# A change to a kernel

A Trainium2 kernel in Tile for eight cores. Each change is traced through the code before it is run; then its result is given, and at the end why.

## The inputs

From the reference program:

~~~python
kernel_name = 'mk_adj_resnorm_d2_adj_128_1c81bb'
~~~

The reference program's inputs, by name, type and shape, before any split over the cores:

~~~text
x: bfloat16 [2708, 128]
adj: bfloat16 [2708, 2708]
L0_gnn_msg_w: bfloat16 [128, 256]
L0_gnn_msg_b: bfloat16 [128]
L0_gnn_upd_w: bfloat16 [128, 256]
L0_gnn_upd_b: bfloat16 [128]
L0_gnn_ln_w: bfloat16 [128]
L0_gnn_ln_b: bfloat16 [128]
L1_gnn_Wq: bfloat16 [128, 128]
L1_gnn_bq: bfloat16 [128]
L1_gnn_Wk: bfloat16 [128, 128]
L1_gnn_bk: bfloat16 [128]
L1_gnn_Wv: bfloat16 [128, 128]
L1_gnn_bv: bfloat16 [128]
L1_gnn_Ws: bfloat16 [128, 128]
L1_gnn_bs: bfloat16 [128]
L1_gnn_Wb: bfloat16 [384, 1]
~~~

## The kernel

This version passes the check below. Parts that the changes do not touch are left out, as marked.

~~~python
import contextlib
import numpy as np
import ml_dtypes
import concourse.bass as bass
import concourse.tile as tile
from concourse import mybir
BF = mybir.dt.bfloat16
F32 = mybir.dt.float32
U16 = mybir.dt.uint16
I16 = mybir.dt.int16
I32 = mybir.dt.int32
U8 = mybir.dt.uint8
A = mybir.AluOpType
AX = mybir.AxisListType
ACT = mybir.ActivationFunctionType
N = 2708
D = 128
NC = 8
R = 339
P = 113
T = 3
LAST = N - R
# ... lines 23 to 25 left out
NSEG = 16
K = 24
NE = 8
E = NE * 128
ECAP = 1020
LMAX = 60.0
H, C = 4, 32
def input_shard_spec():
    return {}
def kernel(tc, ins, outs):
# ... lines 36 to 49 left out
    cparts = dict(
        ident=np.eye(128, dtype=f),
# ... lines 52 to 57 left out
        headsel=(pp[:, None] // C == np.arange(H)[None, :]).astype(f),
# ... lines 59 to 67 left out
    with contextlib.ExitStack() as es:
        cpool = es.enter_context(tc.sbuf_pool(name="cpool", bufs=1))
        wk = es.enter_context(tc.sbuf_pool(name="wk", bufs=2))
# ... lines 71 to 73 left out
        def small():
            return ps_s.tile([128, 512], F32, name="ps_small")
        def big():
            return ps_b.tile([128, 512], F32, name="ps_big")
        def acc():
            return ps_a.tile([128, 512], F32, name="ps_acc")
# ... lines 80 to 83 left out
        ones = cpool.tile([1, 128], BF, name="ones")
# ... lines 85 to 97 left out
        adjt = [a[0:P] for a in adjb]
# ... lines 99 to 115 left out
        nc.sync.dma_start(out=adjt[1][:, 0:8 * SEG], in_=adj_v[:, 1, 0:8 * SEG])
        nc.sync.dma_start(out=own[:], in_=own_d[bass.ds(pid, 1), :, :].rearrange("o p t -> (o p) t"))
        nc.sync.dma_start(out=xall[:, 2:7], in_=x[2 * R:7 * R, :].rearrange("(s p t) c -> p s t c", s=5, t=T))
        nc.sync.dma_start(out=adjt[1][:, 8 * SEG:N], in_=adj_v[:, 1, 8 * SEG:N])
        nc.sync.dma_start(out=xall[:, 7], in_=x[LAST:N, :].rearrange("(p t) c -> p t c", t=T))
        nc.sync.dma_start(out=xo[:], in_=x[bass.ds(base, R), :].rearrange("(p t) c -> p t c", t=T))
        nc.sync.dma_start(out=adjt[2][:], in_=adj_v[:, 2, :])
# ... lines 123 to 125 left out
        for i, n in enumerate(["L0_gnn_msg_b", "L0_gnn_upd_b", "L1_gnn_bq", "L1_gnn_bs", "L1_gnn_bk", "L1_gnn_bv"]):
            nc.sync.dma_start(out=brow[:, i], in_=ins[n][:].unsqueeze(0))
        nc.sync.dma_start(out=bcol[:, 0:1], in_=ins["L1_gnn_bk"][:].unsqueeze(1))
        nc.sync.dma_start(out=bcol[:, 1:2], in_=ins["L1_gnn_bv"][:].rearrange("(h c) -> c h", h=H).unsqueeze(2))
        nc.sync.dma_start(out=bcol[:, 2:3], in_=ins["L1_gnn_bq"][:].unsqueeze(1))
# ... lines 131 to 138 left out
        trii1 = cv["trii"][:, P - 1:P]
        ident, headsel = cv["ident"], cv["headsel"]
        steps = []
        def at(when, fn, *args):
            steps.append((when, len(steps), fn, args))
        def emit():
            for _, _, fn, args in sorted(steps, key=lambda e: e[:2]):
                fn(*args)
            steps.clear()
        V, S, G, PE = nc.vector, nc.scalar, nc.gpsimd, nc.tensor
        def lnorm_stats(src, name):
            st = wk.tile([P, nc.vector.BN_STATS_DIM], F32, name=name + "_st")
            mv = wk.tile([P, nc.vector.BN_AGGR_DIM], F32, name=name + "_mv")
            rs = wk.tile([P, 1], F32, name=name + "_rs")
            nc.vector.bn_stats(out=st[:], in_=src)
            nc.vector.bn_aggr(out=mv[:], in_=st[:])
# ... lines 155 to 166 stand in the diff
        MTa = [cpool.tile([128, NE, P], BF, name=f"MTa{t}") for t in range(T)]
        idxl = [cpool.tile([128, NE * 8], U16, name=f"idxl{t}") for t in range(T)]
        aii = [cpool.tile([P, 1], F32, name=f"aii{t}") for t in range(T)]
        dia = [cpool.tile([P, P], BF, name=f"dia{t}") for t in range(T)]
        W = 3 * K + 3
        tab = [cpool.tile([P, W], BF, name=f"tab{t}") for t in range(T)]
        rid = cpool.tile([P, 1], F32, name="rid")
        nc.gpsimd.iota(rid[:], pattern=[[0, 1]], base=1, channel_multiplier=1, allow_small_or_imprecise_dtypes=True)
        for t in range(T):
            nc.gpsimd.tensor_copy(out=tab[t][:, 3 * K + 2:3 * K + 3], in_=rid[:])
        cand = [cpool.tile([P, NSEG * 8], F32, name=f"cand{t}") for t in range(T)]
        deg = cpool.tile([P, T], F32, name="deg")
        ncap = cpool.tile([P, T], F32, name="ncap")
        sel = [cpool.tile([128, NE, 3], BF, name=f"sel{t}") for t in range(T)]
        selb = [cpool.tile([128, NE, W], BF, name=f"selb{t}") for t in range(T)]
        top = [cpool.tile([P, K], F32, name=f"top{t}") for t in range(T)]
        def halves(a, ty):
            return a[:].bitcast(ty).rearrange("p (k two) -> p k two", two=2)
        def key_copy(t, c0, c1, eng=S):
            (S.copy if eng is S else eng.tensor_copy)(out=halves(key[t], BF)[:, c0:c1, 1], in_=adjt[t][:, c0:c1])
        def seg_max(t, s):
            V.max(out=cand[t][:, 8 * s:8 * s + 8], in_=key[t][:, s * SEG:min(N, (s + 1) * SEG)])
        cnd = [cpool.tile([P, NSEG * 8], F32, name=f"cnd{t}") for t in range(T)]
        off = [cpool.tile([P, 2], F32, name=f"off{t}") for t in range(T)]
        dist = [cpool.tile([P, E], BF, name=f"dist{t}") for t in range(2)]
        po_t, kb_t, ohk_t, prod_t, rhs_t, pi_t, pq_t = {}, {}, {}, {}, {}, {}, {}
        def edge_chain(t, w):
            val = halves(top[t], BF)[:, :, 1]
            def c_cnd():
                V.scalar_tensor_tensor(out=cnd[t][:], in0=halves(cand[t], U16)[:, :, 0], scalar=own[:, t:t + 1], in1=cand[t][:], op0=A.not_equal, op1=A.mult)
# ... lines 197 to 200 left out
            def c_deg():
                vj = wk.tile([P, K], F32, name="vj")
                V.tensor_scalar(out=vj[:], in0=val, scalar1=0.0, scalar2=0.0, op0=A.is_gt, op1=A.add, accum_out=deg[:, t:t + 1])
            def c_pre():
                degb = wk.tile([P, 1], BF, name="degb")
                V.tensor_copy(out=degb[:], in_=deg[:, t:t + 1])
                po = po_t[t] = small()
# ... lines 208 to 223 left out
            def c_sel(h):
                pq = big()
# ... lines 226 to 246 left out
            def c_rhs():
                rhs2 = rhs_t[t] = wk.tile([128, 2, NE, 8], BF, name="rhs2")
                V.tensor_tensor(out=rhs2[:], in0=sel[t][:, :, 0:2].rearrange("p i b -> p b i").unsqueeze(3).to_broadcast([128, 2, NE, 8]),
                                in1=cv["maskg2"].rearrange("p (b g) -> p b g", b=2).unsqueeze(2).to_broadcast([128, 2, NE, 8]), op=A.mult)
            def c_idx():
                pi = small()
                for b in range(2):
                    PE.matmul(pi[:, 0:NE * 8], lhsT=cv["r16"], rhs=rhs_t[t][:, b].rearrange("p a b -> p (a b)"), start=(b == 0), stop=(b == 1))
                V.tensor_copy(out=idxl[t][:], in_=pi[:, 0:NE * 8])
# ... lines 256 to 278 left out
            at(w + 9.2, lambda: G.indirect_copy(G0[t][:, 0:ECAP], dT[:], idxl[t][:], True))
        def mt_build(t, h):
            pt = big()[:].bitcast(BF)
            for i in range(4):
                PE.transpose(pt[:, i * 114:i * 114 + P], M[t][:, (4 * h + i) * 128:(4 * h + i + 1) * 128], ident[0:P, 0:P])
            S.copy(out=MT[t][:, 4 * h:4 * h + 4], in_=pt[:, 0:4 * 114].rearrange("k (s p) -> k s p", s=4)[:, :, 0:P])
        def mta_build(t, eng, h0, h1):
            eng.tensor_tensor(out=MTa[t][:, h0:h1], in0=MT[t][:, h0:h1], in1=sel[t][:, h0:h1, 2].unsqueeze(2).to_broadcast([128, h1 - h0, P]), op=A.mult)
        def diagonal(t):
            cdj = wk.tile([P, NSEG * 8], F32, name="cdj")
# ... lines 289 to 317 stand in the diff
        aggT = cpool.tile([128, T, P], BF, name="aggT")
        x1 = cpool.tile([P, T, D], BF, name="x1")
        xb = cpool.tile([P, T, D], F32, name="xb")
        dT = cpool.tile([128, COLS], BF, name="dT")
        wT = cpool.tile([128, 4, 128], BF, name="wT")
        wvp = cpool.tile([128, 128], BF, name="wvp")
        bvp = cpool.tile([1, 128], BF, name="bvp")
        xoT = cpool.tile([128, R], BF, name="xoT")
        s_sb = cpool.tile([P, T, D], BF, name="s_sb")
        gd = cpool.tile([P, T, D], BF, name="gd")
        def weights(w):
            pw = small()[:].bitcast(BF)
            for i in range(2):
                PE.transpose(pw[:, i * 128:(i + 1) * 128], wmu[:, w, i * 128:(i + 1) * 128], ident)
            S.copy(out=wT[:, 2 * w:2 * w + 2].rearrange("p a b -> p (a b)"), in_=pw[:, 0:256])
        def own_xT():
            px = small()[:].bitcast(BF)
            for t in range(T):
                PE.transpose(px[:, t * 114:t * 114 + P], xo[:, t, :], ident[0:P, 0:P])
            S.copy(out=xoT[:].rearrange("k (t p) -> k t p", t=T), in_=px[:, 0:342].rearrange("k (t p) -> k t p", t=T)[:, :, 0:P])
        def own_s():
            psx = small()
            for t in range(T):
                o = psx[0:P, t * D:(t + 1) * D]
                PE.matmul(o, lhsT=xoT[:, t * P:(t + 1) * P], rhs=wT[:, 0], start=True, stop=False)
                PE.matmul(o, lhsT=ones[:, 0:P], rhs=brow[:, 0], start=False, stop=True)
            S.copy(out=s_sb[:].rearrange("p t d -> p (t d)"), in_=psx[0:P, 0:T * D])
        def own_d_msg():
            psd = small()
            for t in range(T):
                o = psd[0:P, t * D:(t + 1) * D]
                PE.matmul(o, lhsT=xoT[:, t * P:(t + 1) * P], rhs=wT[:, 0], start=True, stop=False)
                PE.matmul(o, lhsT=ones[:, 0:P], rhs=brow[:, 0], start=False, stop=False)
                PE.matmul(o, lhsT=xoT[:, t * P:(t + 1) * P], rhs=wT[:, 1], start=False, stop=True)
            S.activation(out=gd[:].rearrange("p t d -> p (t d)"), in_=psd[0:P, 0:T * D], func=ACT.Gelu)
        xt_t = {}
        def d_xT(s):
            pt = big()[:].bitcast(BF)
# ... lines 356 to 359 left out
        def d_rows(s, h):
            pd = big()
# ... lines 362 to 364 left out
        def w_prep():
            G.tensor_copy(out=wvp[:].rearrange("k (c h) -> k c h", h=H), in_=w1[:, 2].rearrange("k (h c) -> k c h", h=H))
            G.tensor_copy(out=bvp[:].rearrange("k (c h) -> k c h", h=H), in_=brow[:, 5].rearrange("k (h c) -> k c h", h=H))
        def x_bias():
# ... lines 369 to 374 left out
        def l0_msg(t, h):
            msg = pm_t[t, h] = wk.tile([128, 4, D], BF, name=f"msg{h}")
            pm = big()
            for i in range(4):
                j = 4 * h + i
                o = pm[:, i * D:(i + 1) * D]
                PE.matmul(o, lhsT=M[t][:, j * 128:(j + 1) * 128], rhs=s_sb[:, t], start=True, stop=False)
                PE.matmul(o, lhsT=G0[t][:, j * 128:(j + 1) * 128], rhs=ident, start=False, stop=True)
            S.activation(out=msg[:].rearrange("p a b -> p (a b)"), in_=pm[:], func=ACT.Gelu)
        def l0_agg(t, h):
            for i in range(4):
                PE.matmul(pa_t[t][:, 0:P], lhsT=pm_t[t, h][:, i], rhs=MTa[t][:, 4 * h + i], start=False, stop=(h == 1 and i == 3))
            if h == 1:
                S.copy(out=aggT[:, t], in_=pa_t[t][:, 0:P])
        h_t = [cpool.tile([P, D], F32, name=f"h{t}") for t in range(T)]
        st_t = {}
        def u_gelu(t):
            pu = small()
            o = pu[0:P, 0:D]
            PE.matmul(o, lhsT=xoT[:, t * P:(t + 1) * P], rhs=wT[:, 2], start=True, stop=False)
            PE.matmul(o, lhsT=ones[:, 0:P], rhs=brow[:, 1], start=False, stop=False)
            PE.matmul(o, lhsT=aggT[:, t], rhs=wT[:, 3], start=False, stop=True)
            S.activation(out=h_t[t][:], in_=o, func=ACT.Gelu)
        def u_add(t):
            V.tensor_tensor(out=h_t[t][:], in0=h_t[t][:], in1=xo[:, t], op=A.add)
        def u_stats(t, n):
            st = st_t[t, n] = wk.tile([P, V.BN_STATS_DIM], F32, name=f"st{n}")
            V.bn_stats(out=st[:], in_=h_t[t][:])
        def u_aggr(t, n):
            mv = st_t[t, n, "mv"] = wk.tile([P, V.BN_AGGR_DIM], F32, name=f"mv{n}")
            V.bn_aggr(out=mv[:], in_=st_t[t, n][:])
        def u_rstd(t, n):
            rs = st_t[t, n, "rs"] = wk.tile([P, 1], F32, name=f"rs{n}")
            G.tensor_scalar(out=rs[:], in0=st_t[t, n, "mv"][:, 1:2], scalar1=1e-5, scalar2=None, op0=A.add)
            G.tensor_tensor(out=rs[:], in0=rs[:], in1=pexp[0:P], op=A.pow)
        def u_ln1a(t):
            V.scalar_tensor_tensor(out=h_t[t][:], in0=h_t[t][:], scalar=st_t[t, 0, "mv"][:, 0:1], in1=bc[:, 0], op0=A.subtract, op1=A.mult)
        def u_ln1b(t):
            V.scalar_tensor_tensor(out=h_t[t][:], in0=h_t[t][:], scalar=st_t[t, 0, "rs"][:], in1=xb[:, t], op0=A.mult, op1=A.add)
        def u_ln2(t):
            V.tensor_scalar(out=x1[:, t], in0=h_t[t][:], scalar1=st_t[t, 1, "mv"][:, 0:1], scalar2=st_t[t, 1, "rs"][:], op0=A.subtract, op1=A.mult)
# ... lines 416 to 422 stand in the diff
            at(w + .9, l0_msg, t, 1)
            at(w + 1.7, l0_agg, t, 0)
            at(w + 2.3, l0_agg, t, 1)
# ... lines 426 to 432 stand in the diff
        pvd = cpool.tile([P, T, D + H], BF, name="pvd")
        zb = cpool.tile([P, T], F32, name="zb")
        xrh = cpool.tile([P, T, D], F32, name="xrh")
        xs = cpool.tile([P, T, D], F32, name="xs")
        wa = cpool.tile([P, D], F32, name="wa")
        wb = cpool.tile([P, D], F32, name="wb")
# ... lines 439 to 445 stand in the diff
        nb = cpool.tile([128, 4], BF, name="nb")
        nn = cpool.tile([H, 4], F32, name="nn")
        ex = cpool.tile([H, 4], F32, name="ex")
        V.memset(ex[:, 0:2], 0.125)
        V.memset(ex[:, 2:4], 0.5)
        lab = [cpool.tile([128, D], F32, name=f"lab{i}") for i in range(2)]
        labb = [cpool.tile([128, D], BF, name=f"labb{i}") for i in range(2)]
        lna = cpool.tile([128, 2], F32, name="lna")
        def lb_gram():
            pw = small()
            for i in range(2):
                PE.matmul(pw[:, i * D:(i + 1) * D], lhsT=w1[:, i], rhs=w1[:, i], start=True, stop=True)
            for i in range(2):
                S.copy(out=lab[i][:], in_=pw[:, i * D:(i + 1) * D])
        def lb_mask():
            blk = headsel.unsqueeze(2).to_broadcast([128, H, C])
            for i in range(2):
                G.tensor_tensor(out=labb[i][:].rearrange("p (h c) -> p h c", h=H), in0=lab[i][:].rearrange("p (h c) -> p h c", h=H), in1=blk, op=A.mult)
                b = bcol[:, 2 - 2 * i:3 - 2 * i]
                G.tensor_tensor(out=nb[:, 2 + i:3 + i], in0=b, in1=b, op=A.mult)
        def lb_square():
            pw = small()
            for i in range(2):
                PE.matmul(pw[:, i * D:(i + 1) * D], lhsT=labb[i][:], rhs=labb[i][:], start=True, stop=True)
            for i in range(2):
                S.activation(out=lab[i][:], in_=pw[:, i * D:(i + 1) * D], func=ACT.Square, accum_out=lna[:, i:i + 1])
            S.copy(out=nb[:, 0:2], in_=lna[:])
        def lb_norm():
            pw = small()
            PE.matmul(pw[0:H, 0:4], lhsT=headsel, rhs=nb[:], start=True, stop=True)
            S.copy(out=nn[:], in_=pw[0:H, 0:4])
        def lb_bound():
            G.tensor_tensor(out=nn[:], in0=nn[:], in1=ex[:], op=A.pow)
            G.tensor_scalar(out=nn[:, 0:2], in0=nn[:, 0:2], scalar1=float(np.sqrt(D)), scalar2=None, op0=A.mult)
            G.tensor_tensor(out=nn[:, 0:2], in0=nn[:, 0:2], in1=nn[:, 2:4], op=A.add)
            G.tensor_tensor(out=nn[:, 0:1], in0=nn[:, 0:1], in1=nn[:, 1:2], op=A.mult)
# ... lines 482 to 497 stand in the diff
            nc.vector.tensor_copy(out=blk[:], in_=headsel.unsqueeze(1).to_broadcast([128, C, H]))
            mean = sp.tile([128, 128], F32, name="sl_mean")
            nc.vector.memset(mean[:], 1.0 / D)
            cols = sp.tile([128, 8], BF, name="sl_cols")
            for i, n in enumerate(["L0_gnn_msg_b", "L0_gnn_upd_b", "L0_gnn_ln_w", "L0_gnn_ln_b", "L1_gnn_bq", "L1_gnn_bk", "L1_gnn_bv", "L1_gnn_bs"]):
                nc.sync.dma_start(out=cols[:, i:i + 1], in_=ins[n][:].unsqueeze(1))
            wbc = sp.tile([128, 3], BF, name="sl_wbc")
            nc.sync.dma_start(out=wbc[:], in_=ins["L1_gnn_Wb"][:, :].rearrange("(a k) o -> k (a o)", a=3))
            cf = sp.tile([128, 8], F32, name="sl_cf")
            nc.vector.tensor_copy(out=cf[:], in_=cols[:])
            gw = sp.tile([128, 2], F32, name="sl_gw")
            nc.vector.tensor_tensor(out=gw[:, 0:1], in0=wbc[:, 0:1], in1=wbc[:, 2:3], op=A.add)
            nc.vector.tensor_tensor(out=gw[:, 1:2], in0=wbc[:, 1:2], in1=wbc[:, 2:3], op=A.subtract)
            x1t, ab, dn = adjb
            kT, vT = keyb[0][:].bitcast(BF)[:, 0:N], keyb[0][:].bitcast(BF)[:, N:2 * N]
# ... lines 513 to 518 left out
            nc.vector.tensor_copy(out=dn[:, 0:7 * R], in_=dT[:, 0:7 * R])
            nc.vector.tensor_copy(out=dn[:, 7 * R:N], in_=dT[:, 7 * R + DUP:COLS])
            def col_norm(dst, src, tmp):
                pn = small()
                nc.tensor.matmul(pn[:, 0:1], lhsT=mean[:], rhs=src, start=True, stop=True)
                V.tensor_tensor(out=tmp[:, 0:1], in0=src, in1=pn[:, 0:1], op=A.subtract)
                V.tensor_tensor(out=tmp[:, 1:2], in0=tmp[:, 0:1], in1=tmp[:, 0:1], op=A.mult)
                nc.tensor.matmul(pn[:, 1:2], lhsT=mean[:], rhs=tmp[:, 1:2], start=True, stop=True)
                V.tensor_scalar(out=tmp[:, 1:2], in0=pn[:, 1:2], scalar1=1e-5, scalar2=None, op0=A.add)
                nc.gpsimd.tensor_tensor(out=tmp[:, 1:2], in0=tmp[:, 1:2], in1=pexp[:], op=A.pow)
                V.tensor_tensor(out=dst, in0=tmp[:, 0:1], in1=tmp[:, 1:2], op=A.mult)
            with tc.For_i(0, N, 1) as i:
                nc.sync.dma_start(out=ab[:], in_=adj[bass.ds(i, 1), :].rearrange("o c -> (o c)").partition_broadcast(128))
                nc.sync.dma_start(out=xc[:], in_=x[bass.ds(i, 1), :].rearrange("o c -> c o"))
                pu = small()
                nc.tensor.matmul(pu[:, 0:1], lhsT=wT[:, 0], rhs=xc[:], start=True, stop=True)
                V.tensor_tensor(out=cs[:, 0:1], in0=pu[:, 0:1], in1=cf[:, 0:1], op=A.add)
# ... lines 536 to 544 left out
                V.tensor_tensor(out=cs[:, 3:4], in0=cs[:, 3:4], in1=xc[:], op=A.add)
                col_norm(x1t[:, bass.ds(i, 1)], cs[:, 3:4], cs[:, 4:6])
            for c0 in range(0, N, 512):
                c1 = min(N, c0 + 512)
                for j, (dst, w) in enumerate(((kT, w1[:, 1]), (vT, wvp[:]))):
                    pk = big()
                    nc.tensor.matmul(pk[:, 0:c1 - c0], lhsT=w, rhs=x1t[:, c0:c1], start=True, stop=True)
                    V.tensor_scalar(out=dst[:, c0:c1], in0=pk[:, 0:c1 - c0], scalar1=bcf[:, j:j + 1], scalar2=None, op0=A.add)
            with tc.For_i(0, N, 1) as i:
                nc.sync.dma_start(out=ab[:], in_=adj[bass.ds(i, 1), :].rearrange("o c -> (o c)").partition_broadcast(128))
                V.tensor_copy(out=xc[:], in_=x1t[:, bass.ds(i, 1)])
                pu = small()
                nc.tensor.matmul(pu[:, 0:1], lhsT=w1[:, 0], rhs=xc[:], start=True, stop=True)
                nc.tensor.matmul(pu[:, 1:2], lhsT=w1[:, 3], rhs=xc[:], start=True, stop=True)
                V.tensor_scalar(out=cs[:, 0:1], in0=pu[:, 0:1], scalar1=cf[:, 4:5], scalar2=float(1.0 / np.sqrt(np.float32(C))), op0=A.add, op1=A.mult)
                V.tensor_tensor(out=cs[:, 1:2], in0=pu[:, 1:2], in1=cf[:, 7:8], op=A.add)
                V.tensor_scalar(out=qb[:], in0=blk[:].rearrange("p c h -> p (c h)"), scalar1=cs[:, 0:1], scalar2=None, op0=A.mult)
                V.tensor_scalar(out=big_b[:], in0=ab[:], scalar1=0.0, scalar2=-1e30, op0=A.is_equal, op1=A.mult)
                for c0 in range(0, N, 512):
                    c1 = min(N, c0 + 512)
                    pk = big()
                    nc.tensor.matmul(pk[:, 0:c1 - c0], lhsT=qb[:], rhs=kT[:, c0:c1], start=True, stop=True)
                    V.tensor_tensor(out=big_a[:, c0:c1], in0=pk[:, 0:c1 - c0], in1=big_b[:, c0:c1], op=A.add)
                V.tensor_reduce(out=cs[:, 2:3], in_=big_a[:], axis=AX.X, op=A.max)
                V.tensor_scalar(out=big_a[:], in0=big_a[:], scalar1=cs[:, 2:3], scalar2=None, op0=A.subtract)
                nc.scalar.activation(out=big_a[:], in_=big_a[:], func=ACT.Exp)
                V.scalar_tensor_tensor(out=big_b[:], in0=ab[:], scalar=0.0, in1=big_a[:], op0=A.not_equal, op1=A.mult, accum_out=cs[:, 3:4])
                V.scalar_tensor_tensor(out=big_a[:], in0=big_b[:], scalar=1.0, in1=vT[:], op0=A.mult, op1=A.mult, accum_out=cs[:, 4:5])
                V.tensor_scalar(out=cs[:, 3:4], in0=cs[:, 3:4], scalar1=1e-30, scalar2=None, op0=A.max)
                V.reciprocal(out=cs[:, 3:4], in_=cs[:, 3:4])
                V.tensor_tensor(out=cs[:, 4:5], in0=cs[:, 4:5], in1=cs[:, 3:4], op=A.mult)
                V.tensor_tensor(out=cs[:, 5:6], in0=cs[:, 4:5], in1=gw[:, 0:1], op=A.mult)
                V.scalar_tensor_tensor(out=cs[:, 5:6], in0=cs[:, 1:2], scalar=gw[:, 1:2], in1=cs[:, 5:6], op0=A.mult, op1=A.add)
                nc.tensor.matmul(pu[:, 2:3], lhsT=mean[:], rhs=cs[:, 5:6], start=True, stop=True)
                nc.scalar.activation(out=cs[:, 7:8], in_=pu[:, 2:3], func=ACT.Tanh, scale=0.5 * D)
                V.tensor_scalar(out=cs[:, 7:8], in0=cs[:, 7:8], scalar1=0.5, scalar2=0.5, op0=A.mult, op1=A.add)
                V.tensor_tensor(out=cs[:, 8:9], in0=cs[:, 1:2], in1=cs[:, 4:5], op=A.subtract)
                V.tensor_scalar(out=cs[:, 8:9], in0=cs[:, 8:9], scalar1=cs[:, 7:8], scalar2=cs[:, 4:5], op0=A.mult, op1=A.add)
# ... lines 583 to 663 stand in the diff
            G.tensor_copy(out=bcf[:], in_=bcol[:, 0:2])
        dum = cpool.tile([1, 1], F32, name="dum")
        V.memset(dum[:], 0.0)
        at(11.0, lambda: S.activation(out=dum[:], in_=dum[:], func=ACT.Gelu))
        at(12.0, weights, 0)
        at(12.3, weights, 1)
        for i, w in enumerate((12.7, 13.3, 14.0)):
            at(w, key_copy, 0, *CH[i])
        at(15.6, key_copy, 1, 0, 8 * SEG, S)
        at(17.5, key_copy, 1, 8 * SEG, N, G)
        at(20.5, key_copy, 2, 0, 8 * SEG, G)
# ... lines 675 to 754 stand in the diff
~~~

## The check

Each version is built for the chip and then run in the instruction-level simulator with its race detector on. The run must end, and the outputs must be finite and agree with the reference within bounds. A version can fail by a data race, a semaphore race, a deadlock, NaN or inf, wrong values, a read of memory that it has not written, or a refusal by the build. The simulator fills memory that was never written with NaN and refuses most reads of bytes that still belong to an earlier tile. Tile gives a tile its slot at its first write; tiles of one tag take their slots in the order in which the code first writes them, while other ready work may be reordered; a deadlock over slots is found when the kernel is built. The race detector takes semaphore waits and drains, with what follows from them, as order. Queue order serves between TensorE's matmuls and transposes, except in the row-tile case below; on another engine it does not order a compute instruction's write after an earlier compute instruction's read, whatever the distance. It also counts as data races, when nothing orders them, two engines on one PSUM bank and 32-partition quadrant, reads included; two matmuls from different row tiles of one tiling mode into one bank and quadrant; and two Pool instructions in which different Q7 cores both read or both write the same 16 partitions, the cores being counted from each operand's start partition. A wait on an engine's compute instruction covers its earlier compute instructions. Most reads of SBUF or PSUM bytes last written under another tensor's name are refused, padding included.

## Change 1, to the kernel above

~~~diff
--- before.py
+++ after.py
@@ -155,12 +155,10 @@
             nc.gpsimd.tensor_scalar(out=rs[:], in0=mv[:, 1:2], scalar1=1e-5, scalar2=None, op0=A.add)
             nc.gpsimd.tensor_tensor(out=rs[:], in0=rs[:], in1=pexp[0:P], op=A.pow)
             return mv, rs
-        fc = cpool.tile([P, T, 6], F32, name="fc")
         fj = cpool.tile([P, N], BF, name="fj")
         cneg = cpool.tile([128, 2], F32, name="cneg")
         nc.vector.memset(cneg[:, 1:2], -LMAX)
-        x1T = cpool.tile([128, T, P + 1], BF, name="x1T")
-        nc.vector.memset(x1T[:, :, P:P + 1], 0.0)
+        x1T = cpool.tile([128, T, P], BF, name="x1T")
         lflag = cpool.tile([H, 1], BF, name="lflag")
         M = [cpool.tile([P, E], BF, name=f"M{t}") for t in range(T)]
         MT = [cpool.tile([128, NE, P], BF, name=f"MT{t}") for t in range(T)]
@@ -289,29 +287,30 @@
             V.scalar_tensor_tensor(out=cdj[:], in0=halves(cand[t], U16)[:, :, 0], scalar=own[:, t:t + 1], in1=halves(cand[t], BF)[:, :, 1],
                                    op0=A.is_equal, op1=A.mult, accum_out=aii[t][:])
             S.mul(out=dia[t][:], in_=ident[0:P, 0:P], mul=aii[t][:])
-        fn = cpool.tile([P, T, 4], F32, name="fn")
+        NF = T * (4 + 3)
+        fl = cpool.tile([P, NF + 2 * T], F32, name="fl")
+        flb = cpool.tile([P, NF + 2 * T], BF, name="flb")
+        fs = cpool.tile([1, 2], F32, name="fs")
         def negatives(t, i):
-            S.activation(out=fj[:, 0:N // 4], in_=adjt[t][:, i * (N // 4):(i + 1) * (N // 4)], func=ACT.Relu, scale=-1.0, accum_out=fn[:, t, i:i + 1])
+            S.activation(out=fj[:, 0:N // 4], in_=adjt[t][:, i * (N // 4):(i + 1) * (N // 4)], func=ACT.Relu, scale=-1.0, accum_out=fl[:, 4 * t + i:4 * t + i + 1])
         def row_flags(t):
             cval = halves(cand[t], BF)[:, :, 1]
-            g = fc[:, t]
-            S.activation(out=fj[:, 0:NSEG], in_=cval[:, 7::8], func=ACT.Sign, accum_out=g[:, 0:1])
-            S.activation(out=fj[:, 0:NSEG * 8], in_=cval, func=ACT.Sign, accum_out=g[:, 1:2])
-            S.activation(out=g[:, 4:5], in_=aii[t][:], func=ACT.Sign)
-            S.activation(out=g[:, 3:4], in_=off[t][:, 1:2], func=ACT.Relu, scale=-1.0, bias=ncap[:, t:t + 1])
+            o = 4 * T + 3 * t
+            S.activation(out=fj[:, 0:NSEG], in_=cval[:, 7::8], func=ACT.Sign, accum_out=fl[:, o:o + 1])
+            S.activation(out=fj[:, 0:NSEG * 8], in_=cval, func=ACT.Sign, accum_out=fl[:, o + 1:o + 2])
+            S.activation(out=fl[:, o + 2:o + 3], in_=off[t][:, 1:2], func=ACT.Relu, scale=-1.0, bias=ncap[:, t:t + 1])
+            S.activation(out=fl[:, NF + t:NF + t + 1], in_=aii[t][:], func=ACT.Sign)
         def edge_caps():
             G.tensor_scalar(out=ncap[:], in0=deg[:], scalar1=-2.0 * ECAP, scalar2=None, op0=A.add)
-        def add_flags():
-            add = lambda o, a, b: G.tensor_tensor(out=o, in0=a, in1=b, op=A.add)
-            add(fn[:, :, 0:2], fn[:, :, 0:2], fn[:, :, 2:4])
-            add(fc[:, :, 2], fn[:, :, 0], fn[:, :, 1])
-            add(fc[:, :, 4], fc[:, :, 4], deg[:])
-            G.tensor_tensor(out=fc[:, :, 1], in0=fc[:, :, 1], in1=fc[:, :, 4], op=A.subtract)
-            add(fc[:, :, 0:2], fc[:, :, 0:2], fc[:, :, 2:4])
-            add(fc[:, :, 0], fc[:, :, 0], fc[:, :, 1])
-            add(fc[:, 0, 0:1], fc[:, 0, 0:1], fc[:, 1, 0:1])
-            add(fc[:, 0, 0:1], fc[:, 0, 0:1], fc[:, 2, 0:1])
-            S.activation(out=x1T[0:P, T - 1, P:P + 1], in_=fc[:, 0, 0:1], func=ACT.Sign)
+        def core_flag():
+            S.copy(out=fl[:, NF + T:NF + 2 * T], in_=deg[:])
+            S.activation(out=flb[:, 0:4 * T], in_=fl[:, 0:4 * T], func=ACT.Sign)
+            S.copy(out=flb[:, 4 * T:NF + 2 * T], in_=fl[:, 4 * T:NF + 2 * T])
+            pf = small()
+            PE.matmul(pf[0:1, 0:NF + 2 * T], lhsT=trii1[0:P], rhs=flb[:], start=True, stop=True)
+            S.activation(out=fj[0:1, 0:2 * T], in_=pf[0:1, NF:NF + 2 * T], func=ACT.Copy, scale=-1.0, accum_out=fs[:, 0:1])
+            S.activation(out=fj[0:1, 0:NF], in_=pf[0:1, 0:NF], func=ACT.Copy, accum_out=fs[:, 1:2])
+            S.activation(out=yo[0:1, 0, D:D + 1], in_=fs[:, 1:2], func=ACT.Sign, bias=fs[:, 0:1])
         G0 = [cpool.tile([128, E], BF, name=f"G0_{t}") for t in range(T)]
         for t in range(T):
             nc.vector.memset(G0[t][:, ECAP:E], 0.0)
@@ -416,7 +415,7 @@
         def u_out(t):
             pt = small()[:].bitcast(BF)
             PE.transpose(pt[:, 0:P], x1[:, t], ident[0:P, 0:P])
-            V.tensor_copy(out=x1T[:, t, 0:P], in_=pt[:, 0:P])
+            V.tensor_copy(out=x1T[:, t], in_=pt[:, 0:P])
         def layer0(t, w, u, r1, r2):
             at(w, l0_own, t)
             at(w + .1, l0_msg, t, 0)
@@ -426,7 +425,7 @@
             for when, fn_, a in ((u, u_gelu, ()), (u + .8, u_add, ()), (u + 1.1, u_stats, (0,)), (u + 1.45, u_aggr, (0,)), (r1, u_rstd, (0,)), (u + 1.75, u_ln1a, ()),
                                  (r1 + 1.0, u_ln1b, ()), (r1 + 1.4, u_stats, (1,)), (r1 + 1.75, u_aggr, (1,)), (r2, u_rstd, (1,)), (r2 + .9, u_ln2, ()), (r2 + 1.3, u_out, ())):
                 at(when, fn_, t, *a)
-        xg = cpool.tile([128, T, NC, P + 1], BF, name="xg")
+        xg = cpool.tile([128, T, NC, P], BF, name="xg")
         q = cpool.tile([P, T, D], BF, name="q")
         kvo = cpool.tile([P, T, 2 * D], BF, name="kvo")
         lii = cpool.tile([P, T, H], F32, name="lii")
@@ -439,7 +438,8 @@
         bcf = cpool.tile([128, 2], F32, name="bcf")
         kv = cpool.tile([128, COLS], F32, name="kv")
         kvb = kv[:].bitcast(BF).rearrange("k (s p t two) -> k s p t two", s=NC, t=T, two=2)
-        yo = cpool.tile([P, T, D], BF, name="yo")
+        yo = cpool.tile([P, T, D + 1], BF, name="yo")
+        V.memset(yo[:, :, D:D + 1], 0.0)
         G1 = [cpool.tile([128, E], F32, name=f"G1_{t}") for t in range(T)]
         for t in range(T):
             nc.vector.memset(G1[t][:, ECAP:E], 0.0)
@@ -482,16 +482,14 @@
         def lb_flag():
             S.activation(out=nn[:, 1:2], in_=nn[:, 0:1], func=ACT.Relu, bias=cneg[0:H, 1:2], scale=float(1.1 / np.sqrt(C)))
             S.activation(out=lflag[:], in_=nn[:, 1:2], func=ACT.Sign)
+        ff = cpool.tile([1, 2], F32, name="ff")
+        fi = cpool.tile([1, 1], I32, name="fi")
         def flag_count():
             pf = small()
-            nc.tensor.matmul(pf[0:1, 0:T * NC], lhsT=trii1, rhs=xg[:, :, :, P], start=True, stop=True)
-            nc.tensor.matmul(pf[0:1, T * NC:T * NC + 1], lhsT=trii1[0:H], rhs=lflag[:], start=True, stop=True)
-            ff = cpool.tile([1, 2], F32, name="ff")
-            fi = cpool.tile([1, 1], I32, name="fi")
-            fjj = cpool.tile([1, T * NC + 1], F32, name="fjj")
-            nc.scalar.activation(out=fjj[:], in_=pf[0:1, 0:T * NC + 1], func=ACT.Copy, accum_out=ff[:, 0:1])
-            nc.gpsimd.tensor_copy(out=fi[:], in_=ff[:, 0:1])
-            return fi
+            PE.matmul(pf[0:1, 0:NC], lhsT=trii1[0:P], rhs=yg[:, 0, :, D], start=True, stop=True)
+            PE.matmul(pf[0:1, NC:NC + 1], lhsT=trii1[0:H], rhs=lflag[:], start=True, stop=True)
+            S.activation(out=fj[0:1, 0:NC + 1], in_=pf[0:1, 0:NC + 1], func=ACT.Copy, accum_out=ff[:, 0:1])
+            G.tensor_copy(out=fi[:], in_=ff[:, 0:1])
         def dense_path():
             sp = cpool
             blk = sp.tile([128, C, H], F32, name="sl_blk")
@@ -583,81 +581,112 @@
                 V.tensor_tensor(out=cs[:, 8:9], in0=cs[:, 8:9], in1=xc[:], op=A.add)
                 col_norm(cb[:, 1:2], cs[:, 8:9], cs[:, 9:11])
                 nc.sync.dma_start(out=out[bass.ds(i, 1), :].rearrange("o c -> c o"), in_=cb[:, 1:2])
-        def own_rows(t):
+        def own_proj(t):
             pq = small()
             for i, (w, b) in enumerate(((w1[:, 0], brow[:, 2]), (w1[:, 1], brow[:, 4]), (wvp[:], bvp[:]), (w1[:, 3], brow[:, 3]))):
                 o = pq[0:P, i * D:(i + 1) * D]
-                nc.tensor.matmul(o, lhsT=x1T[:, t, 0:P], rhs=w, start=True, stop=False)
-                nc.tensor.matmul(o, lhsT=ones[:, 0:P], rhs=b, start=False, stop=True)
-            nc.scalar.mul(out=q[:, t], in_=pq[0:P, 0:D], mul=float(1.0 / np.sqrt(np.float32(C))))
-            nc.scalar.copy(out=kvo[:, t], in_=pq[0:P, D:3 * D])
-            nc.scalar.mul(out=xrh[:, t], in_=pq[0:P, 3 * D:4 * D], mul=0.5)
-            nc.gpsimd.tensor_tensor(out=xs[:, t], in0=xrh[:, t], in1=x1[:, t], op=A.add)
+                PE.matmul(o, lhsT=x1T[:, t], rhs=w, start=True, stop=False)
+                PE.matmul(o, lhsT=ones[:, 0:P], rhs=b, start=False, stop=True)
+            S.mul(out=q[:, t], in_=pq[0:P, 0:D], mul=float(1.0 / np.sqrt(np.float32(C))))
+            S.copy(out=kvo[:, t], in_=pq[0:P, D:3 * D])
+            S.mul(out=xrh[:, t], in_=pq[0:P, 3 * D:4 * D], mul=0.5)
+        def own_xs(t):
+            G.tensor_tensor(out=xs[:, t], in0=xrh[:, t], in1=x1[:, t], op=A.add)
+        def own_logit(t):
             lj = wk.tile([P, D], F32, name="lj")
-            nc.vector.tensor_tensor(out=lj[:], in0=q[:, t], in1=kvo[:, t, 0:D], op=A.mult)
-            nc.vector.tensor_reduce(out=lii[:, t], in_=lj[:].rearrange("p (h c) -> p h c", h=H), axis=AX.X, op=A.add)
-        def own_exp(t):
+            V.tensor_tensor(out=lj[:], in0=q[:, t], in1=kvo[:, t, 0:D], op=A.mult)
             pd = wk.tile([P, 1], F32, name="pd")
-            nc.vector.tensor_scalar(out=pd[:], in0=aii[t][:], scalar1=0.0, scalar2=-1e4, op0=A.is_equal, op1=A.mult)
-            nc.vector.tensor_scalar(out=lii[:, t], in0=lii[:, t], scalar1=pd[:], scalar2=None, op0=A.add)
-            nc.scalar.activation(out=pvd[:, t, D:D + H], in_=lii[:, t], func=ACT.Exp)
-            nc.vector.tensor_tensor(out=pvd[:, t, 0:D].rearrange("p (c h) -> p c h", h=H), in0=kvo[:, t, D:2 * D].rearrange("p (c h) -> p c h", h=H),
-                                    in1=pvd[:, t, D:D + H].unsqueeze(1).to_broadcast([P, C, H]), op=A.mult)
+            V.tensor_scalar(out=pd[:], in0=aii[t][:], scalar1=0.0, scalar2=-1e4, op0=A.is_equal, op1=A.mult)
+            V.tensor_reduce(out=lii[:, t], in_=lj[:].rearrange("p (h c) -> p h c", h=H), axis=AX.X, op=A.add)
+            V.tensor_scalar(out=lii[:, t], in0=lii[:, t], scalar1=pd[:], scalar2=None, op0=A.add)
+            S.activation(out=pvd[:, t, D:D + H], in_=lii[:, t], func=ACT.Exp)
+        def own_pv(t):
+            V.tensor_tensor(out=pvd[:, t, 0:D].rearrange("p (c h) -> p c h", h=H), in0=kvo[:, t, D:2 * D].rearrange("p (c h) -> p c h", h=H),
+                            in1=pvd[:, t, D:D + H].unsqueeze(1).to_broadcast([P, C, H]), op=A.mult)
             zj = wk.tile([P, D], F32, name="zj")
-            nc.vector.scalar_tensor_tensor(out=zj[:], in0=xrh[:, t], scalar=1.0, in1=wb[:], op0=A.mult, op1=A.mult, accum_out=zb[:, t:t + 1])
+            V.scalar_tensor_tensor(out=zj[:], in0=xrh[:, t], scalar=1.0, in1=wb[:], op0=A.mult, op1=A.mult, accum_out=zb[:, t:t + 1])
         def kv_table(t, h, split):
             s = slice(h * 4, (h + 1) * 4)
             for j, w in enumerate((w1[:, 1], wvp[:])):
                 pk = big()
-                PE.matmul(pk[:, 0:452], lhsT=w, rhs=xg[:, t, s, 0:P], start=True, stop=True)
+                PE.matmul(pk[:, 0:452], lhsT=w, rhs=xg[:, t, s], start=True, stop=True)
                 o, i = kvb[:, s, :, t, j], pk[:, 0:452].rearrange("k (s p) -> k s p", s=4)
                 if split and j:
                     V.tensor_scalar(out=o, in0=i, scalar1=bcf[:, j:j + 1], scalar2=None, op0=A.add)
                 else:
                     S.activation(out=o, in_=i, func=ACT.Identity, bias=bcf[:, j:j + 1])
         def layer1_gather(t):
-            nc.gpsimd.indirect_copy(G1[t][:, 0:ECAP], kv[:], idxl[t][:], True)
-        def layer1(t):
-            gb = G1[t][:].bitcast(BF).rearrange("p (c two) -> p c two", two=2)
-            pr = wk.tile([128, E], BF, name="pr")
-            for j in range(2):
-                pq = big()
-                nc.tensor.matmul(pq[:], lhsT=q[:, t], rhs=M[t][:, j * 512:(j + 1) * 512], start=True, stop=True)
-                nc.vector.tensor_tensor(out=pr[:, j * 512:(j + 1) * 512], in0=pq[:], in1=gb[:, j * 512:(j + 1) * 512, 0], op=A.mult)
+            G.indirect_copy(G1[t][:, 0:ECAP], kv[:], idxl[t][:], True)
+        qe = [cpool.tile([128, E], BF, name=f"qe{t}") for t in range(T)]
+        pr_t = [cpool.tile([128, E], BF, name=f"pr{t}") for t in range(2)]
+        pvp_t = [cpool.tile([128, NE, D + H], BF, name=f"pvp{t}") for t in range(2)]
+        pv_t, pl_t, o_t = {}, {}, {}
+        den_t = [cpool.tile([P, H], F32, name=f"den{t}") for t in range(T)]
+        ot_t = [cpool.tile([P, D], F32, name=f"ot{t}") for t in range(T)]
+        df_t = [cpool.tile([P, D], F32, name=f"df{t}") for t in range(T)]
+        o2_t = [cpool.tile([P, D], F32, name=f"o2{t}") for t in range(T)]
+        z_t = cpool.tile([P, T], F32, name="z_t")
+        def a_q(t, h):
+            pq = big()
+            PE.matmul(pq[:], lhsT=q[:, t], rhs=M[t][:, h * 512:(h + 1) * 512], start=True, stop=True)
+            S.copy(out=qe[t][:, h * 512:(h + 1) * 512], in_=pq[:])
+        def gcol(t):
+            return G1[t][:].bitcast(BF).rearrange("p (c two) -> p c two", two=2)
+        def a_prod(t, h):
+            r = slice(h * 512, (h + 1) * 512)
+            V.tensor_tensor(out=pr_t[t % 2][:, r], in0=qe[t][:, r], in1=gcol(t)[:, r, 0], op=A.mult)
+        def a_v(t, h):
+            pv = pv_t[t, h] = big()[:].bitcast(BF)
+            for i in range(4):
+                PE.transpose(pv[:, i * D:(i + 1) * D], gcol(t)[:, (4 * h + i) * 128:(4 * h + i + 1) * 128, 1], ident)
+        def a_logit(t, h):
             pl = small()
-            for i in range(NE):
-                nc.tensor.matmul(pl[:, i * H:(i + 1) * H], lhsT=pr[:, i * 128:(i + 1) * 128], rhs=headsel, start=True, stop=True)
-            pvp = wk.tile([128, NE, D + H], BF, name="pvp")
-            nc.scalar.activation(out=pvp[:, :, D:D + H], in_=pl[:, 0:NE * H].rearrange("p (a b) -> p a b", b=H), func=ACT.Exp)
-            for g0, g1 in ((0, 4), (4, 8)):
-                pv = big()[:].bitcast(BF)
-                for i in range(g0, g1):
-                    nc.tensor.transpose(pv[:, (i - g0) * D:(i - g0 + 1) * D], gb[:, i * 128:(i + 1) * 128, 1], ident)
-                n = g1 - g0
-                nc.vector.tensor_tensor(out=pvp[:, g0:g1, 0:D].rearrange("p a (c h) -> p a c h", h=H),
-                                        in0=pv[:, 0:n * D].rearrange("p (a c h) -> p a c h", a=n, h=H),
-                                        in1=pvp[:, g0:g1, D:D + H].unsqueeze(2).to_broadcast([128, n, C, H]), op=A.mult)
-            po = acc()
-            nc.tensor.matmul(po[0:P, 0:D + H], lhsT=ident[0:P, 0:P], rhs=pvd[:, t], start=True, stop=False)
-            for i in range(NE):
-                nc.tensor.matmul(po[0:P, 0:D + H], lhsT=MT[t][:, i], rhs=pvp[:, i], start=False, stop=(i == NE - 1))
-            den = wk.tile([P, H], F32, name="den")
-            nc.vector.tensor_scalar(out=den[:], in0=po[0:P, D:D + H], scalar1=1e-30, scalar2=None, op0=A.max)
-            nc.vector.reciprocal(out=den[:], in_=den[:])
-            o = wk.tile([P, D], F32, name="o")
-            nc.vector.tensor_tensor(out=o[:].rearrange("p (c h) -> p c h", h=H), in0=po[0:P, 0:D].rearrange("p (c h) -> p c h", h=H),
-                                    in1=den[:].unsqueeze(1).to_broadcast([P, C, H]), op=A.mult)
-            z = wk.tile([P, 1], F32, name="z")
+            for i in range(4):
+                j = 4 * h + i
+                PE.matmul(pl[:, i * H:(i + 1) * H], lhsT=pr_t[t % 2][:, j * 128:(j + 1) * 128], rhs=headsel, start=True, stop=True)
+            S.activation(out=pvp_t[t % 2][:, 4 * h:4 * h + 4, D:D + H], in_=pl[:, 0:4 * H].rearrange("p (a b) -> p a b", b=H), func=ACT.Exp)
+        def a_pv(t, h):
+            g = slice(4 * h, 4 * h + 4)
+            pvp = pvp_t[t % 2]
+            V.tensor_tensor(out=pvp[:, g, 0:D].rearrange("p a (c h) -> p a c h", h=H), in0=pv_t[t, h][:, 0:4 * D].rearrange("p (a c h) -> p a c h", a=4, h=H),
+                            in1=pvp[:, g, D:D + H].unsqueeze(2).to_broadcast([128, 4, C, H]), op=A.mult)
+        def a_own(t):
+            po = o_t[t] = acc()
+            PE.matmul(po[0:P, 0:D + H], lhsT=ident[0:P, 0:P], rhs=pvd[:, t], start=True, stop=False)
+        def a_out(t, h):
+            for i in range(4):
+                j = 4 * h + i
+                PE.matmul(o_t[t][0:P, 0:D + H], lhsT=MT[t][:, j], rhs=pvp_t[t % 2][:, j], start=False, stop=(j == NE - 1))
+        def a_den(t):
+            V.tensor_scalar(out=den_t[t][:], in0=o_t[t][0:P, D:D + H], scalar1=1e-30, scalar2=2.0, op0=A.max, op1=A.mult)
+        def a_rec(t):
+            V.reciprocal(out=den_t[t][:], in_=den_t[t][:])
+        def a_div(t):
+            V.tensor_tensor(out=ot_t[t][:].rearrange("p (c h) -> p c h", h=H), in0=o_t[t][0:P, 0:D].rearrange("p (c h) -> p c h", h=H),
+                            in1=den_t[t][:].unsqueeze(1).to_broadcast([P, C, H]), op=A.mult)
+        def a_gate(t):
             zj = wk.tile([P, D], F32, name="zj")
-            nc.vector.scalar_tensor_tensor(out=zj[:], in0=o[:], scalar=0.5, in1=wa[:], op0=A.mult, op1=A.mult, accum_out=z[:])
-            nc.scalar.activation(out=z[:], in_=z[:], func=ACT.Tanh, bias=zb[:, t:t + 1])
-            df = wk.tile([P, D], F32, name="df")
-            o2 = wk.tile([P, D], F32, name="o2")
-            nc.vector.scalar_tensor_tensor(out=df[:], in0=o[:], scalar=-0.5, in1=xrh[:, t], op0=A.mult, op1=A.add)
-            nc.vector.scalar_tensor_tensor(out=o2[:], in0=o[:], scalar=0.5, in1=xs[:, t], op0=A.mult, op1=A.add)
-            nc.vector.scalar_tensor_tensor(out=df[:], in0=df[:], scalar=z[:], in1=o2[:], op0=A.mult, op1=A.add)
-            mv, rs = lnorm_stats(df[:], "ln3")
-            nc.vector.tensor_scalar(out=yo[:, t], in0=df[:], scalar1=mv[:, 0:1], scalar2=rs[:], op0=A.subtract, op1=A.mult)
+            V.scalar_tensor_tensor(out=zj[:], in0=ot_t[t][:], scalar=1.0, in1=wa[:], op0=A.mult, op1=A.mult, accum_out=z_t[:, t:t + 1])
+            S.activation(out=z_t[:, t:t + 1], in_=z_t[:, t:t + 1], func=ACT.Tanh, bias=zb[:, t:t + 1])
+        def a_diff(t):
+            V.tensor_tensor(out=df_t[t][:], in0=xrh[:, t], in1=ot_t[t][:], op=A.subtract)
+        def a_sum(t):
+            V.tensor_tensor(out=o2_t[t][:], in0=xs[:, t], in1=ot_t[t][:], op=A.add)
+        def a_mix(t):
+            V.scalar_tensor_tensor(out=df_t[t][:], in0=df_t[t][:], scalar=z_t[:, t:t + 1], in1=o2_t[t][:], op0=A.mult, op1=A.add)
+        def a_stats(t):
+            st = st_t[t, 2] = wk.tile([P, V.BN_STATS_DIM], F32, name="st2")
+            V.bn_stats(out=st[:], in_=df_t[t][:])
+        def a_ln(t):
+            V.tensor_scalar(out=yo[:, t, 0:D], in0=df_t[t][:], scalar1=st_t[t, 2, "mv"][:, 0:1], scalar2=st_t[t, 2, "rs"][:], op0=A.subtract, op1=A.mult)
+        def layer1(t, w, r):
+            for dt_, fn_, a in ((.05, a_prod, (0,)), (.1, a_v, (0,)), (.2, a_v, (1,)), (.65, a_prod, (1,)), (.9, a_logit, (0,)), (1.0, a_own, ()), (1.45, a_pv, (0,)),
+                                (1.5, a_logit, (1,)), (1.95, a_out, (0,)), (2.1, a_pv, (1,)), (2.5, a_out, (1,)), (3.1, a_den, ()), (3.3, a_rec, ()),
+                                (3.5, a_div, ()), (3.85, a_gate, ()), (4.0, a_diff, ()), (4.2, a_sum, ()), (4.5, a_mix, ()), (4.9, a_stats, ()), (5.25, u_aggr, (2,))):
+                at(w + dt_, fn_, t, *a)
+            at(r, u_rstd, t, 2)
+            at(r + .9, a_ln, t)
+            at(r + 1.3, send_out, t)
         def gates():
             G.tensor_tensor(out=wa[:], in0=bc[:, 2], in1=bc[:, 4], op=A.add)
             G.tensor_tensor(out=wb[:], in0=bc[:, 3], in1=bc[:, 4], op=A.subtract)
@@ -675,80 +704,88 @@
         at(22.1, key_copy, 2, 8 * SEG, N, G)
         for s in range(NSEG):
             at(13.5 + .25 * s, seg_max, 0, s)
-            at(17.7 + .48 * s, seg_max, 1, s)
-            at(25.3 + .29 * s, seg_max, 2, s)
+            at(17.7 + .5 * s, seg_max, 1, s)
+            at(25.6 + .4 * s, seg_max, 2, s)
         edge_chain(0, 17.6)
-        edge_chain(1, 25.2)
-        edge_chain(2, 30.0)
+        edge_chain(1, 25.5)
+        edge_chain(2, 32.0)
         for w, fn_, a in ((16.8, d_xT, (0,)), (17.4, d_xT, (2,)), (18.0, d_rows, (0, 0)), (18.3, d_rows, (0, 1)), (18.7, d_xT, (4,)),
-                          (19.3, d_rows, (2, 0)), (19.6, d_rows, (2, 1)), (20.0, d_xT, (6,)), (20.6, d_rows, (4, 0)), (20.9, d_rows, (4, 1)),
-                          (21.2, own_xT, ()), (22.8, d_rows, (6, 0)), (23.1, d_rows, (6, 1)), (24.5, own_s, ()), (24.9, own_d_msg, ()),
-                          (23.7, w_prep, ()), (32.7, x_bias, ()), (33.8, gates, ()),
-                          (22.5, lb_gram, ()), (24.4, lb_mask, ()), (25.9, lb_square, ()), (27.0, lb_norm, ()), (34.2, lb_bound, ()), (37.0, lb_flag, ())):
+                          (19.3, d_rows, (2, 0)), (19.6, d_rows, (2, 1)), (20.0, d_xT, (6,)), (22.3, d_rows, (4, 0)), (23.3, d_rows, (4, 1)),
+                          (23.7, d_rows, (6, 0)), (24.0, d_rows, (6, 1)), (24.6, own_xT, ()), (27.0, own_s, ()), (27.5, own_d_msg, ()),
+                          (23.7, w_prep, ()), (24.5, x_bias, ()), (25.7, gates, ()),
+                          (42.0, lb_gram, ()), (44.5, lb_mask, ()), (47.3, lb_square, ()), (49.5, lb_norm, ()), (52.3, lb_bound, ()), (60.0, lb_flag, ())):
             at(w, fn_, *a)
-        at(27.3, diagonal, 0)
-        at(26.0, mt_build, 0, 0)
-        at(26.4, mt_build, 0, 1)
-        at(30.9, mta_build, 0, G, 0, NE)
-        layer0(0, 30.8, 33.6, 38.4, 43.3)
-        at(34.5, diagonal, 1)
-        at(36.2, mt_build, 1, 0)
-        at(36.6, mt_build, 1, 1)
-        at(39.4, mta_build, 1, V, 0, 4)
-        at(39.9, mta_build, 1, V, 4, NE)
-        layer0(1, 38.4, 41.2, 44.0, 46.0)
-        at(39.6, diagonal, 2)
-        at(40.2, mt_build, 2, 0)
-        at(40.7, mt_build, 2, 1)
-        at(41.5, mta_build, 2, V, 0, 4)
-        at(42.0, mta_build, 2, V, 4, NE)
-        layer0(2, 43.2, 46.0, 47.8, 49.7)
-        for i in range(4):
-            at((27.2, 27.9, 28.6, 31.4)[i], negatives, 0, i)
-            at((36.0, 37.0, 37.7, 38.3)[i], negatives, 1, i)
-            at(41.1 + .6 * i, negatives, 2, i)
-        at(43.2, edge_caps)
-        for t in range(T):
-            at(45.2, row_flags, t)
-        at(46.4, add_flags)
+        at(29.9, diagonal, 0)
+        at(28.0, mt_build, 0, 0)
+        at(28.2, mt_build, 0, 1)
+        at(30.7, mta_build, 0, G, 0, NE)
+        layer0(0, 30.7, 33.9, 37.7, 39.5)
+        at(34.3, diagonal, 1)
+        at(34.5, mt_build, 1, 0)
+        at(34.7, mt_build, 1, 1)
+        at(35.6, mta_build, 1, V, 0, 4)
+        at(37.4, mta_build, 1, V, 4, NE)
+        layer0(1, 38.2, 41.0, 44.4, 46.2)
+        at(41.6, diagonal, 2)
+        at(41.2, mt_build, 2, 0)
+        at(41.4, mt_build, 2, 1)
+        at(41.9, mta_build, 2, V, 0, 4)
+        at(42.4, mta_build, 2, V, 4, NE)
+        layer0(2, 44.4, 47.1, 48.9, 50.7)
+        yg = cpool.tile([P, T, NC, D + 1], BF, name="yg")
         with tc.manual_schedule(), contextlib.ExitStack() as ces:
             cc = None
-            def open_cc():
+            def open_cc(shared):
                 nonlocal cc
-                cc = ces.enter_context(tc.collective(replica_groups=[list(range(NC))], shared_outs=[xg[:]], sems=T))
+                ces.close()
+                cc = ces.enter_context(tc.collective(replica_groups=[list(range(NC))], shared_outs=[shared], sems=T))
             def send(t):
                 cc.remote_dma_broadcast_einops(xg[:, t], x1T[:, t], remote_sem=cc.sems[t], repeat="R k p -> S k R p")
             def recv(t):
                 cc.wait_inc(cc.sems[t], 16, acquire=[xg[:, t]])
-            at(45.0, open_cc)
-            at(45.3, send, 0)
-            at(48.1, send, 1)
-            at(51.3, send, 2)
-            at(47.75, recv, 0)
-            at(50.6, recv, 1)
-            at(53.3, recv, 2)
-            for h in range(2):
-                at(48.0 + h, kv_table, 0, h, False)
-                at(50.7 + h, kv_table, 1, h, False)
-                at(53.4 + h, kv_table, 2, h, True)
-            at(51.5, own_rows, 0)
-            at(52.0, own_rows, 1)
-            at(55.0, own_rows, 2)
-            for t in range(T):
-                at(56.0 + .1 * t, layer1_gather, t)
-                at(56.0 + 1. * t, own_exp, t)
-            emit()
-            fi = flag_count()
-        yg = cpool.tile([P, T, NC, D], BF, name="yg")
-        with tc.collective(replica_groups=[list(range(NC))], shared_outs=[yg[:]], sems=T) as cc:
-            for t in range(T):
-                layer1(t)
+            def send_out(t):
                 cc.remote_dma_broadcast_einops(yg[:, t], yo[:, t], remote_sem=cc.sems[t], repeat="R p c -> S p R c")
-            for t in range(T):
+            def recv_out(t):
                 cc.wait_inc(cc.sems[t], 16, acquire=[yg[:, t]])
                 p0 = -(-(DUP - t) // T)
-                nc.sync.dma_start(out=out[0:7 * R, :].rearrange("(s p t) c -> p s t c", s=7, t=T)[:, :, t], in_=yg[:, t, 0:7])
-                nc.scalar.dma_start(out=out[LAST:N, :].rearrange("(p t) c -> p t c", t=T)[p0:P, t], in_=yg[p0:P, t, 7])
-        fv = nc.values_load(fi[0:1, 0:1], min_val=0, max_val=T * NC * 128)
+                nc.sync.dma_start(out=out[0:7 * R, :].rearrange("(s p t) c -> p s t c", s=7, t=T)[:, :, t], in_=yg[:, t, 0:7, 0:D])
+                nc.sync.dma_start(out=out[LAST:N, :].rearrange("(p t) c -> p t c", t=T)[p0:P, t], in_=yg[p0:P, t, 7, 0:D])
+            at(43.9, open_cc, xg[:])
+            at(44.45, send, 0)
+            at(48.2, send, 1)
+            at(52.4, send, 2)
+            at(48.25, recv, 0)
+            at(51.6, recv, 1)
+            at(54.2, recv, 2)
+            for h in range(2):
+                at(48.3 + h, kv_table, 0, h, False)
+                at(51.7 + h, kv_table, 1, h, False)
+                at(54.3 + .1 * h, kv_table, 2, h, True)
+            at(52.5, own_proj, 0)
+            at(53.0, own_proj, 1)
+            at(55.5, own_proj, 2)
+            z = 57.0
+            for t in range(T):
+                at((53.0, 53.4, 56.9)[t], own_xs, t)
+                at((53.5, 53.9, 56.2)[t], own_logit, t)
+                at(56.9 + .4 * t, own_pv, t)
+                at(z + 3.9 * t, layer1_gather, t)
+                for h in range(2):
+                    at(z + .2 + 1.0 * t + .5 * h, a_q, t, h)
+                for i in range(4):
+                    at(z + 3.2 + .05 * i + (0, 2.6, 3.7)[t], negatives, t, i)
+                at(z + 7.4, row_flags, t)
+            at(56.8, edge_caps)
+            at(z + 7.7, core_flag)
+            e = z + 11.7
+            at(e - .1, lambda: open_cc(yg[:]))
+            layer1(0, z + 3.9, e + .1)
+            layer1(1, z + 7.8, e + 1.6)
+            layer1(2, e, e + 5.5)
+            for t in range(T):
+                at(e + 8. + t, recv_out, t)
+            at(e + 12., flag_count)
+            emit()
+        fv = nc.values_load(fi[0:1, 0:1], min_val=0, max_val=NC + H)
         with tc.If(fv > 0):
             dense_path()
~~~

### Trace

**Step 1. The hunks.**
1. `fc` goes. `x1T` shrinks to `[128, T, P]` and loses its pad memset.
2. `fl`, `flb` (27 columns) and `fs` replace `fn`/`fc`. `core_flag` replaces `add_flags` and takes one `small()` bank.
3. `u_out` writes all of `x1T[:, t]`.
4. `xg` becomes `[128, T, NC, P]`.
5. `yo` becomes `[P, T, D + 1]`, with column D memset to 0.
6. `flag_count` reads `yg[:, 0, :, D]`. `ff` and `fi` move out.
7. `own_rows`/`own_exp`/`layer1` split into small functions, with new cpool tiles `qe`, `pr`, `pvp`, `den`, `ot`, `df`, `o2`, `z_t`.
8. New times throughout. Both collectives now sit in the manual schedule through `open_cc(shared)`, with `send_out`/`recv_out`, and `values_load` has limit `NC + H`.

**Step 2. Flag columns: is each one written before `core_flag`?** NF = 3·7 = 21. `negatives` writes 4t+i, that is 0..11. `row_flags` has o = 12, 15, 18 and writes 12..20; it writes NF+t = 21..23 from `aii`. `core_flag` itself copies `deg` to 24..26. With z = 57, the last `negatives` is at 57+3.2+.15+3.7 = 64.05, `edge_caps` at 56.8, `row_flags` at 64.4 and `core_flag` at 64.7. `flb` is covered by 0:12 and 12:27. Nothing is left unwritten.

**Step 3. Can the flag sum go wrong?** The old row value was negatives + full segments + (candidates − sign(aii) − deg) + cap excess. The new one adds columns 0..20 and subtracts 21..26, over rows and tiles together. Valid rows give zero in both. Cap excess apart, the per-column counts in bf16 are at most 128 and exact; the matmul result is fp32. A tile's column sum can pass 256, and `fj` is bf16, so does rounding enter `fs`? The Trainium skill's page on activation tables says the accumulator adds the fp32 results, and `fs` is F32. The rounded junk in `fj` is not the sum. `trii1[0:P]` and `flb[:]` both span 113 partitions.

The last Sign has `in_=fs[:,1:2]`, `bias=fs[:,0:1]`, both on partition 0, and writes one bf16 element of SBUF. That operand set is legal.

**Step 4. Does the flag travel?** `yo` column D is memset on all P rows and tiles; `core_flag` overwrites row 0, tile 0 at 64.7. e = 68.7, and `send_out(0)` is at e+.1+1.3 = 70.1. Shape `yo[:, t]` [113,129] goes into `yg[:, t]` [113,8,129]. `recv_out(0)` at 76.7 acquires `yg[:,0]`; `flag_count` at 80.7 reads [113,8] of it. It gives at most 8, plus at most 4 from `lflag` (set at 60.0): 12 = `NC + H`. `fi` is written by the Pool copy before `values_load`.

The two count matmuls use K = 113 and K = 4, both from partition 0, into columns 0:8 and 8:9 of row 0. The second `start=True` clears bits but not data, and neither accumulates over the other.

**Step 5. Layer 0 order.** t=0: MT at 28.0/28.2, MTa at 30.7, messages 30.8/31.6, aggregation ends 33.0, gelu 33.9, first aggr 35.35, rstd 37.7, ln1b 38.7, second aggr 39.45, rstd 39.5, out 40.8, send 44.45. t=1: aggregation 40.5 before 41.0, aggr 42.45 before 44.4, 46.15 before 46.2, out 47.5, send 48.2. t=2: 46.7 before 47.1, 48.55 before 48.9, 50.65 before 50.7, out 52.0, send 52.4.

Is M ready for the earlier `mt_build`? Its offset from the chain is now 10.4, 9.0 and 9.2, and the old t=0 worked at 8.4. `sel` feeds `rhs2`, `idxl` and then the gather at w+9.2 = 26.8, 34.7, 41.2; MTa at 30.7, 35.6, 41.9 comes after each. Segment maxima end at 17.25, 25.2, 31.6, before the chains at 17.6, 25.5, 32.0.

`diagonal` at 29.9, 34.3, 41.6 precedes `l0_own` at 30.7, 38.2, 44.4. The bodies of `l0_own`, `x_bias` and much of the chain are left out.

**Step 6. First collective.** Open 43.9; recv 48.25, 51.6, 54.2 each follow the matching send, and `kv_table` starts at 48.3, 51.7, 54.3. `rhs=xg[:, t, s]` is 4·113 = 452 columns, under 512. Each core sends t before waiting for t, so there is no circle between cores. `open_cc` closes the first context at e−.1 = 68.6, after all its waits are emitted; `send_out` calls come later and see the new `cc`. What the close does inside is not printed.

**Step 7. Layer 1 arrival.** `own_proj` 52.5, 53.0, 55.5; `own_xs` 53.0, 53.4, 56.9; `own_logit` 53.5, 53.9, 56.2; `own_pv` 56.9, 57.3, 57.7. Gathers 57, 60.9, 64.8 come after `kv` is whole (54.4). Products are at 60.95, 64.85, 68.75. G1's tail from ECAP has its memset.

**Step 8. Do held PSUM slots make a cycle?** `a_q` evacuates its bank at once. `a_v` holds two `big()` banks from w+.1/.2 to `a_pv` at w+1.45/2.1. No other `big()` of layer 1 falls inside: the last `a_q` is at 59.7, and the next tile's `a_v` is 3.9 later or at 68.8. `acc` is held from w+1.0 to w+3.5: 61.9–64.4, 65.8–68.3, 69.7–72.2, never two. `pl` is evacuated within its function. Two `big()` slots therefore suffice; their count is unprinted.

**Step 9. Do shared buffers hold?** `pr_t` and `pvp_t` serve t=0 and t=2 on one tile. t=0's last read is `a_out` at 63.4, and t=2 writes from 68.75; Tile tracks that dependence. In wk, `mv2`/`rs2` have two slots: t=0 ends with `a_ln` at 69.7, t=2's `mv2` comes at 73.95. `u_rstd(t,2)` at 68.8, 70.3, 74.2 follows `u_aggr` at 66.15, 70.05, 73.95.

**Step 10. Arithmetic.** `max(den,1e-30)·2`, reciprocal and product give ot = o/2. So `xrh − ot`, `xs + ot` and `ot·wa` match the old 0.5 factors. `qe` rounds a one-hot selection of bf16 q, which is exact. `a_div` and `a_pv` take one PSUM input each. The PE writes only PSUM, and Pool touches only SBUF in `own_xs`.

**Step 11. Output.** p0 is 2, 1, 1 for DUP = 7·339−2369 = 4, so the two DMAs per tile name disjoint rows. The move to the sync queue changes no bytes.

**Step 12. Space.** `qe` adds 6144 bytes per partition, `ot`/`df`/`o2` add 1536 over the old wk tiles, `fl`/`flb` 162. `fjj`, `fc`, `fn` and the old `ln3` tags leave. Growth is near 8 KB; the total cannot be formed because the large allocations are left out.

**Step 13. Weighing.** No printed line gives an unordered access, an early read or a slot cycle. The riskiest new access is the matmul's read of `yg[:, 0, :, D]`, which `cc.wait_inc(cc.sems[t], 16, acquire=[yg[:, t]])` closes. The remaining doubt is SBUF space and the mid-schedule close of the collective. The forecast is a pass.

Verdict before the run: it passes the check (chance of passing: 70 in 100).

### Result

The version passed the check.

## Why change 1 passed

A near version read memory that it had not written, or went out of bounds:

~~~text
concourse.bass_interp.WorkerFailure: Worker process crashed during simulation: 1 (exit code 1), 2 (exit code 1), 3 (exit code 1), 4 (exit code 1), 5 (exit code 1), 6 (exit code 1), 7 (exit code 1), 8 (exit code 1)
Worker 1 raised RuntimeError: Attempt to read data for sbuf tensor fl_224 (id: 73) accessed memory that's partially uninitialized
(The other workers' errors are in this exception's `raised`, and on stderr.)
~~~

From that version to this one:

~~~diff
--- before.py
+++ after.py
@@ -774,8 +774,8 @@
                     at(z + .2 + 1.0 * t + .5 * h, a_q, t, h)
                 for i in range(4):
-                    at(z + 3.2 + .05 * i + (0, 3.6, 7.6)[t], negatives, t, i)
+                    at(z + 3.2 + .05 * i + (0, 2.6, 3.7)[t], negatives, t, i)
                 at(z + 7.4, row_flags, t)
             at(56.8, edge_caps)
-            at(z + 7.5, core_flag)
+            at(z + 7.7, core_flag)
             e = z + 11.7
             at(e - .1, lambda: open_cc(yg[:]))
~~~

The place that could most easily have broken is `fl`. It has no memset; 27 columns are filled piecemeal, and `core_flag` reads columns 0 to 11 with `S.activation(out=flb[:, 0:4 * T], in_=fl[:, 0:4 * T], func=ACT.Sign)`. Since `emit()` runs the steps sorted by time, only the numbers given to `at` put the writers ahead of that read.

Here `negatives` for t = 2 stands at 57 + 3.2 + 3.7 = 63.9 to 64.05 and fills columns 8 to 11. `row_flags` stands at 64.4 and `core_flag` at 64.7, so all 27 columns are written.

In the near version the offset was 7.6, which puts those four calls at 67.8 to 67.95, after `core_flag` at 64.5. Tiles 0 and 1 (the latter at 63.8 to 63.95) were in time. The message names `fl_224` as "partially uninitialized"; it names no instruction, but `fl` is read only in `core_flag`, and of its two reads only that Sign over `fl[:, 0:4 * T]` covers the unwritten columns 8 to 11.

What repairs it is the offset `(0, 2.6, 3.7)[t]`; 3.7 would precede 64.5 too. The deciding rule, that the simulator refuses most reads of memory never written, this Sign's read of `fl` among them, rests on the message and the check's description; the order comes from the code.

On a chip. No chip run of this version is shown, and a pass in the simulator leaves that open.

The trace in hindsight. Step 2 decided it: it put the last `negatives` at 64.05 and `core_flag` at 64.7, with every column of `fl` covered, which is the very order the near version broke. Step 13 named the read of `yg` as the riskiest access, while the near run failed at `fl`; the `yg` read is closed as stated, since it waits for the count declared with `acquire=`. The pass settles both open doubts of step 13 for the build and the simulator: the SBUF space and closing the first collective in mid-schedule. Steps 5, 8, 11 and 12 leaned in part on left-out lines: the edge chain, the PSUM slot count, `DUP` and the large allocations.

To carry over. When steps sorted by time numbers fill one tile column by column and a later step reads it whole, compute the time of the last writer for every loop index and compare it with the reader's.
